# A change to a kernel

A Trainium2 kernel in raw Bass. Each change is traced through the code before it is run; then its result is given, and at the end why.

## The inputs

From the reference program:

~~~python
kernel_name = 'mk_conv_preact_d1_conv_nchw128_13a5b9'
~~~

The reference program's inputs, by name, type and shape:

~~~text
x: float32 [2, 128, 256, 256]
L0_conv_D: float32 [1, 128]
L0_conv_A_re0: float32 [128, 64]
L0_conv_A_im0: float32 [128, 64]
L0_conv_C_re0: float32 [2, 128, 64]
L0_conv_C_im0: float32 [2, 128, 64]
L0_conv_log_dt0: float32 [128]
L0_conv_A_re1: float32 [128, 64]
L0_conv_A_im1: float32 [128, 64]
L0_conv_C_re1: float32 [2, 128, 64]
L0_conv_C_im1: float32 [2, 128, 64]
L0_conv_log_dt1: float32 [128]
~~~

## The kernel

This version passes the check below. Parts that the changes do not touch are left out, as marked.

~~~python
import math
from contextlib import ExitStack
import concourse.bass as bass
from concourse import mybir
ALU = mybir.AluOpType
ACT = mybir.ActivationFunctionType
AX = mybir.AxisListType
F32 = mybir.dt.float32
F16 = mybir.dt.float16
I32 = mybir.dt.int32
BF16 = mybir.dt.bfloat16
P = 128
B, C, L = 2, 128, 256
N = 64
GC = 4
G = C // GC
UNITS = G * B
PAIRS = UNITS * 2
LOW, HIGH = 32, 8
ENT = LOW + HIGH
PART = 16
PARTS = C // PART
STRIPS = 4
SECOND = {"ang": (), "whole": (), "frac": (), "sine": (0, 0, 0), "expo": (1, 1, 2),
          "mod": (2, 3, 3), "prod": (4, 5, 5), "swap": 6, "a": (5, 6), "b": (7, 7), "sum": (8, 8),
          "mode": 10, "rows": 11, "high": 12, "low": 12, "y": 13, "ybc": 14}
LATER = {"ang": (1, 1, 2), "whole": (3, 3, 4), "frac": (3, 4, 5), "sine": (5, 6, 7), "expo": (5, 6, 7),
         "mod": (8, 9, 9), "prod": (10, 11, 12), "swap": 13, "a": (13, 14), "b": (15, 16), "sum": (18, 19),
         "mode": 21, "rows": 22, "high": 23, "low": 24, "y": 25, "ybc": 26}
THIRD_BEGINS = 4
THIRD = {**LATER, "ang": (-4, -3, -3)}
PIECES = ((0, HIGH), (HIGH, HIGH + LOW // 2), (HIGH + LOW // 2, ENT))
U_SCALE = 64.0
T_SCALE = float(2 ** 15)
Z_SCALE = 2.0 ** -15
Y_SCALE = 1.0 / (U_SCALE * T_SCALE * Z_SCALE * T_SCALE)
GN_EPS = 1e-5
TINY = 1e-30
MAGIC = 1.5 * 2 ** 23
TWO_PI = 2.0 * math.pi
# ... lines 41 to 45 left out
SPLIT_LEAD = 3
VAR_LEAD = 4
MEAN_LEAD = 8
STAT_LEAD = 12
ROW = GC * 2 * L
W_COLS = L + 2
def conv_block(nc, x, D, params, coefs, out):
    x_v = x.rearrange("b (g c) (p s) w -> b g p c (s w)", c=GC, s=2)
    out_v = out.rearrange("b (g c) (p s) w -> b g p c (s w)", c=GC, s=2)
    v_dram = nc.dram_tensor("v_rows", [C, 2, 2, 2 * L], F16, kind="Internal")
    ctx = ExitStack()
    with ctx:
        def sb(name, shape, dt=F32, where=ctx):
            return where.enter_context(nc.sbuf_tensor(name, shape, dt))
        def pb(name, shape, where=ctx):
            return where.enter_context(nc.psum_tensor(name, shape, F32))
        def sem(name):
            return ctx.enter_context(nc.semaphore(name))
        x_sb = sb("x_sb", [P, 8, GC, 2 * L])
        W = sb("W", [P, 2, GC * 4, W_COLS], F16)
# ... lines 66 to 71 left out
        negm = sb("negm", [P, 2, 2])
# ... lines 73 to 81 left out
        swap = sb("swap", [P, P])
# ... lines 83 to 86 left out
        osc = sb("osc", [P, 2, ENT * 2 * PART])
        g_a = sb("g_a", [P, 2, 2 * HIGH * 2 * PART])
        g_b = sb("g_b", [P, 2, 2 * HIGH * 2 * PART])
# ... lines 90 to 133 left out
        st_ps = pb("st_ps", [P, 512])
# ... lines 135 to 142 left out
        s_dt = sem("dt_ready")
# ... lines 144 to 150 left out
        s_turn = sem("turned_in_psum")
        s_turned = sem("turned_in_sbuf")
        s_diag = sem("steps_diagonal_ready")
        s_first = sem("first_k_turned_in_psum")
        s_firsted = sem("first_k_imaginary_in_sbuf")
        s_kturn = sem("k_turned_in_psum")
        s_kturned = sem("k_turned_in_sbuf")
        s_as = sem("scalar_statistics_chain")
        x_summed = sem("second_group_summed_over_partitions")
        g_ang = sem("angles_ready")
        g_whole = sem("whole_turns_ready")
        g_frac = sem("fractions_ready")
        g_sine = sem("sines_ready")
        g_expo = sem("exponents_ready")
        g_mod = sem("moduli_ready")
        g_tab = sem("tables_ready")
        g_swap = sem("exchanged_in_psum")
        g_ga = sem("g_a_ready")
        g_gb = sem("g_b_ready")
        g_sum = sem("g_ready")
        g_mode = sem("mode_sums_in_psum")
        g_row = sem("rows_in_sbuf")
        g_l1 = sem("row_scale_chain")
        g_vhi = sem("v_hi_ready")
        g_vlo = sem("v_lo_ready")
        g_vfirst = [sem(f"first_v_rows_stored_axis{a}") for a in range(2)]
        g_vout = sem("v_rows_stored")
        g_yps = sem("y_factor_in_psum")
        g_ybc = sem("y_factor_chain")
        x_loaded = [sem(f"x_loaded{i}") for i in range(8)]
        w_first = [[sem(f"first_axis_loaded_pair{n}_channel{i}") for i in range(2)] for n in range(2)]
# ... lines 182 to 186 left out
        stat_ps = sem("partition_sums_in_psum")
        negm_done = sem("negm_done")
        dev_done = sem("dev_done")
        ve_done = sem("ve_done")
# ... lines 191 to 205 left out
        def x_pair(n):
            c = 2 * (n % 2)
            return x_sb[:, n // 2 % 8, c:c + 2, :]
        def out_count(parts):
            return 16 * STRIPS * parts - 32 if parts else 0
        def second_out(n, i, s):
            where = z_ps[:, s, i] if n == PAIRS - 1 else y_ps[:, i]
            return where[:, L * s:L * s + L]
        def mean_count(gg):
            return (1, None, 4)[gg] if gg < 3 else gg + 2
        def dev_count(gg):
            return gg + 2 if gg < 2 else gg + 3
        def table(buf, c, i):
            return flat(buf, c, i).rearrange("p (e a h) -> p e a h", a=2, h=PART)
        def flat(buf, c, i):
            lo, hi = PIECES[i]
            return buf[:, c % 2, lo * 2 * PART:hi * 2 * PART]
        def high(c):
            return table(osc, c, 0)
        def piece(bank, i):
            lo, hi = PIECES[i]
            return bank[:, 0:(hi - lo) * 2 * PART]
        def first_angles(i):
            return piece((p_turn[:, 0], p_turn[:, 1], p_kturn[:, 0])[i], i)
        def first_exponents(i):
            return piece((gen_ps, p_kturn[:, 1], p_first[:, 1])[i], i)
        def first_place(r):
            return (r - 6) // 4, PART * ((r - 6) % 4)
        def first_rows(rows):
            bank, col = first_place(rows.start)
            return p_first[:, bank, col:col + 2 * PART].rearrange("p (a h) -> p a h", a=2)
        def of_part(rows, c, e):
            of = turned[:, rows, PART * c:PART * c + PART] if c or rows.start >= 10 else first_rows(rows)
            return of.unsqueeze(1).to_broadcast([P, e, 2, PART])
        def per_entry(cols):
            return steps[:, cols].unsqueeze(2).unsqueeze(3).to_broadcast([P, cols.stop - cols.start, 2, PART])
        def angle_operands(c, i):
            lo, hi = PIECES[i]
            rows = slice(2, 4) if i == 0 else slice(0, 2)
            return of_part(rows, c, hi - lo), per_entry(slice(0, HIGH) if i == 0 else slice(lo - HIGH, hi - HIGH))
        def exponent_operands(c, i):
            lo, hi = PIECES[i]
            return of_part(slice(4, 6), c, hi - lo), per_entry(
                slice(LOW, LOW + HIGH) if i == 0 else slice(lo - HIGH, hi - HIGH))
        def factor(c, kind, k):
            r = 6 + 4 * kind + 2 * k
            return of_part(slice(r, r + 2), c, HIGH)
        def g_of(buf, c):
            return buf[:, c % 2, :].rearrange("p (k e a h) -> p k e a h", k=2, e=HIGH, a=2)
        swapped = gen_ps[:, 0:HIGH * 2 * PART].rearrange("p (e a h) -> p e a h", e=HIGH, a=2)
        def timetable(j):
            for c in range(1, PARTS):
                at, r = (SECOND, j) if c == 1 else (THIRD if c == 2 else LATER, j - THIRD_BEGINS - PART * (c - 2))
                if r <= at["ybc"]:
                    yield c, at, r
        def counted(steps_of, r):
            return [i for i, step in enumerate(steps_of) if step == r]
        mode_rows = gen_ps[:, :].rearrange("p (h m) -> p m h", m=2 * HIGH)
        @block.sync
        def _(sp):
            sp.dma_start(a_in[:, :], params).then_inc(s_par, 16)
            def load_x(U):
                sp.dma_start(x_sb[:, U % 8], x_v[U % 2, U // 2]).then_inc(x_loaded[U % 8], 16)
            def w_rows(g, first, last):
                return bass.AP(v_dram, (g * GC * 4 + first) * (2 * L),
                               [[2, P], [2 * L, last - first], [1, W_COLS]])
            def load_w(g):
                sp.dma_start(W[:, g % 2, :, :], w_rows(g, 0, GC * 4)).then_inc(w_loaded[g % 2], 16)
            def store_strip(c, q, done):
                ch = PART * c + PART // 2 * (q % 2)
                sp.dma_start(v_dram.ap()[ch:ch + PART // 2, q // 2].rearrange("h l m -> h (l m)"),
                             v16[32 * q:32 * q + PART // 2, :, :].rearrange("h l m -> h (l m)")).then_inc(done, 16)
            def store_rows(c):
                sp.wait_ge(g_vhi, 2 * c + 2)
                sp.wait_ge(g_vlo, 2 * c + 2)
                for q in range(STRIPS):
                    store_strip(c, q, g_vout)
            sp.dma_start(c_in[:, :, :, :, :].rearrange("p i c a n -> p (i c a n)"), coefs).then_inc(s_c, 16)
            load_x(0)
            load_x(1)
            sp.dma_start(d_bc[:, :], D.partition_broadcast(P)).then_inc(s_dbc, 16)
            for U in range(2, 8):
                load_x(U)
            sp.wait_ge(g_vhi, 2)
            sp.wait_ge(g_vlo, 2)
            for a in range(2):
                store_strip(0, 2 * a, g_vfirst[a])
            for a in range(2):
                store_strip(0, 2 * a + 1, g_vout)
            for a in range(2):
                sp.wait_ge(g_vfirst[a], 16)
                for n in range(2):
                    for i in range(2):
                        row = 4 * (2 * n + i) + 2 * a
                        sp.dma_start(W[:, 0, row:row + 2, :], w_rows(0, row, row + 2)
                                     ).then_inc(w_second[n] if a else w_first[n][i], 16)
            sp.wait_ge(w_second[1], 32)
            load_w(1)
            for U in range(UNITS):
                if U + 8 < UNITS:
                    sp.wait_ge(u_done, 2 * U + 2)
                    sp.wait_ge(t_done, 2 * U + 2)
                    load_x(U + 8)
                if U:
                    sp.wait_ge(y_done, 4 * U)
                    sp.dma_start(out_v[(U - 1) % 2, (U - 1) // 2], t_sb[:, (U - 1) % 4, :, :]
                                 ).then_inc(stored[(U - 1) % 4], 16)
                if U == 6:
                    store_rows(1)
                if U % 8 == 6 and U > 6 and U // 8 + 1 < PARTS:
                    store_rows(U // 8 + 1)
                if U % 2 == 0 and U and U // 2 + 1 < G:
                    sp.wait_ge(s2_done, 4 * U)
                    if U % 8 == 6:
                        sp.wait_ge(g_vout, out_count(U // 8 + 2))
                    load_w(U // 2 + 1)
            sp.wait_ge(y_done, 2 * PAIRS - 2)
            sp.dma_start(out_v[1, G - 1, :, 0:2], t_sb[:, 3, 0:2, :]).then_inc(stored[3], 16)
            for i in range(2):
                sp.wait_ge(y_last, 2 * i + 2)
                sp.dma_start(out_v[1, G - 1, :, 2 + i], t_sb[:, 3, 2 + i, :]).then_inc(stored[3], 16)
            for v in range(4):
                sp.wait_ge(stored[v], 16 * (UNITS // 4) + (32 if v == 3 else 0))
        @block.gpsimd
        def _(pool):
# ... lines 331 to 341 left out
            pool.wait_ge(s_const, 7)
            pool.tensor_copy(swap[:, 0:N], ident[:, N:P]).then_inc(s_const, 1)
            pool.tensor_copy(swap[:, N:P], ident[:, 0:N]).then_inc(s_const, 1)
            pool.tensor_tensor(step_diag[:, :, :], steps[0:PART, 0:ENT].unsqueeze(2).to_broadcast([PART, ENT, PART]),
                               ident[0:PART, 0:PART].unsqueeze(1).to_broadcast([PART, ENT, PART]), ALU.mult
                               ).then_inc(s_diag, 1)
            def tt(out, a, b, op):
                return pool.tensor_tensor(out, a, b, op)
            pool.wait_ge(s_sqr, 2)
            pool.tensor_tensor(kw[:, 2, :], kw[:, 0, :], kw[:, 1, :], ALU.add).then_inc(s_k, 1)
            pool.wait_ge(s_dbc, 16)
            pool.tensor_scalar(d_bc[:, :], d_bc[:, :], 1.0 / U_SCALE, None, ALU.mult).then_inc(s_dscaled, 1)
            pool.wait_ge(s_dscaled, 1)
            def newton(gg):
                q, k = gg % 2, gg % 4
                m, r = negm[:, q, :], u_coef[:, k, 0, :]
                d = d_bc[:, GC * gg:GC * gg + GC].unsqueeze(1).to_broadcast([P, 2, GC])
                def wide(col):
                    return col.unsqueeze(2).to_broadcast([P, 2, GC])
                pool.wait_ge(ve_done, gg + 1)
                pool.tensor_tensor(r0[:, q, :], ve[:, q, :], minus_half[:, :], ALU.pow).then_inc(rec_done, 1)
                pool.wait_ge(rec_done, gg + 1)
                pool.tensor_tensor(nw[:, q, 0:2], r0[:, q, :], r0[:, q, :], ALU.mult).then_inc(nw_done, 1)
                pool.wait_ge(nw_done, gg * 4 + 1)
                pool.tensor_tensor(nw[:, q, 2:4], nw[:, q, 0:2], ve[:, q, :], ALU.mult).then_inc(nw_done, 1)
                pool.wait_ge(nw_done, gg * 4 + 2)
                pool.tensor_scalar(nw[:, q, 4:6], nw[:, q, 2:4], -0.5 * U_SCALE, 1.5 * U_SCALE, ALU.mult, ALU.add
                                   ).then_inc(nw_done, 1)
                pool.wait_ge(nw_done, gg * 4 + 3)
                pool.tensor_tensor(r, nw[:, q, 4:6], r0[:, q, :], ALU.mult).then_inc(nw_done, 1)
                pool.wait_ge(nw_done, gg * 4 + 4)
                pool.tensor_tensor(u_coef[:, k, 1, :], r, m, ALU.mult).then_inc(coef_done, 1)
                pool.tensor_tensor(t_coef[:, k, 0, :, :], d, wide(r), ALU.mult).then_inc(coef_done, 1)
                pool.wait_ge(coef_done, gg * 4 + 2)
                pool.tensor_tensor(t_coef[:, k, 1, :, :], t_coef[:, k, 0, :, :], wide(m), ALU.mult).then_inc(coef_done, 1)
                pool.wait_ge(coef_done, gg * 4 + 3)
                pool.tensor_scalar(t_coef[:, k, 0, :, :], t_coef[:, k, 0, :, :], 1.0, None, ALU.add).then_inc(coef_done, 1)
            def low(n):
                if n >= PAIRS:
                    return
                pool.wait_ge(xh_done, n + 1)
                if n >= 4:
                    pool.wait_ge(s1_done, n - 3)
                pool.tensor_tensor(xl[:, n % 4], u_sb[:, n % 4], xh[:, n % 4], ALU.subtract).then_inc(xl_done, 1)
            def residual(n):
                if n >= PAIRS:
                    return
                U, kk, b = n // 2, n // 4 % 4, n // 2 % 2
                pool.wait_ge(coef_done, 4 * (n // 4) + 4)
                if U >= 4:
                    pool.wait_ge(stored[U % 4], 16 * (U // 4))
                for c in (2 * (n % 2), 2 * (n % 2) + 1):
                    ins = pool.tensor_scalar(t_sb[:, U % 4, c, :], x_sb[:, U % 8, c, :],
                                             t_coef[:, kk, 0, b, c:c + 1], t_coef[:, kk, 1, b, c:c + 1],
                                             ALU.mult, ALU.add)
                ins.then_inc(t_done, 1)
            def angles(c, i):
                pool.wait_ge(g_tab, 3 * c - 3)
                of, by = angle_operands(c, i)
                tt(table(ang, c, i), of, by, ALU.mult).then_inc(g_ang, 1)
            def exponents(c, i):
                pool.wait_ge(g_frac, 3 * c + i + 1)
                of, by = exponent_operands(c, i)
                tt(table(ang, c, i), of, by, ALU.mult).then_inc(g_expo, 1)
            def products(c, i):
                pool.wait_ge(g_mod, 3 * c + i + 1)
                pool.wait_ge(g_sine, 3 * c + i + 1)
                tt(flat(osc, c, i), flat(osc, c, i), flat(ang, c, i), ALU.mult).then_inc(g_tab, 1)
            def part_a(c, k):
                pool.wait_ge(g_tab, 3 * c + 1)
                pool.wait_ge(g_mode, c - 1)
                tt(g_of(g_a, c)[:, k], high(c), factor(c, 0, k), ALU.mult).then_inc(g_ga, 1)
            def part_sum(c, k):
                pool.wait_ge(g_gb, 2 * c + k + 1)
                pool.wait_ge(g_ga, 2 * c + k + 1)
                tt(g_of(g_a, c)[:, k], g_of(g_a, c)[:, k], g_of(g_b, c)[:, k], ALU.add).then_inc(g_sum, 1)
            def tables(j):
                for c, at, r in timetable(j):
                    for i in counted(at["prod"], r):
                        products(c, i)
                    for k in counted(at["a"], r):
                        part_a(c, k)
                    for k in counted(at["sum"], r):
                        part_sum(c, k)
                    for i in counted(at["ang"], r):
                        angles(c, i)
                    for i in counted(at["expo"], r):
                        exponents(c, i)
            pool.wait_ge(g_sum, 2)
            pool.wait_ge(s_turned, 2)
            angles(1, 0)
            angles(1, 1)
            newton(0)
            angles(1, 2)
            pool.wait_ge(g_vlo, 2)
            low(0)
            low(1)
            pool.wait_ge(s_kturn, 1)
            residual(0)
            low(2)
            residual(1)
            residual(2)
            for j in range(PAIRS):
                if j == 1:
                    newton(1)
                if j and j % 4 == 0 and j // 4 + 1 < G:
                    newton(j // 4 + 1)
                low(j + SPLIT_LEAD)
# ... lines 450 to 452 left out
        def _(act):
            junk = u_sb[:, 3].rearrange("p c t q -> p (c t q)").bitcast(BF16)
            passes = [0]
            def whole_pass(out, src, func, of, done, **how):
                if passes[0]:
                    act.wait_ge(s_as, passes[0])
                passes[0] += 1
                act.activation(out, src, func, accum_out=of, **how).then_inc(done, 1)
            def unit_mean(U):
                act.wait_ge(x_loaded[U], 16)
                whole_pass(junk, x_sb[:, U].rearrange("p c w -> p (c w)"), ACT.Copy,
                           st[:, U // 2, 2 * (U % 2):2 * (U % 2) + 1], s_as, scale=1.0 / (GC * 2 * L))
            def unit_mean_of_sums(U):
                act.wait_ge(x_summed, U - 1)
                whole_pass(junk[:, 0:L], st_ps[:, L:2 * L], ACT.Copy, negm[:, 1, U - 2:U - 1], s_as,
                           scale=-1.0 / (GC * 2 * L))
            def unit_squares(U):
                whole_pass(junk, x_sb[:, U].rearrange("p c w -> p (c w)"), ACT.Square,
                           sq[:, U // 2, U % 2:U % 2 + 1], s_as, bias=negm[:, U // 2, U % 2:U % 2 + 1])
            def group_mean(gg):
                act.wait_ge(stat_ps, mean_count(gg))
                act.activation(negm[:, gg, :], st_ps[:, 8 * gg:8 * gg + 4].rearrange("p (u s) -> p u s", s=2)[:, :, 0],
                               ACT.Copy, scale=-1.0).then_inc(negm_done, 1)
                act.wait_ge(negm_done, gg + 1)
            def group_squares(gg):
                act.wait_ge(s_as, passes[0])
                act.activation(st[:, 1 - gg, 4:6], sq[:, gg, :], ACT.Copy, scale=1.0 / (GC * 2 * L)).then_inc(dev_done, 4)
            act.wait_ge(s_par, 16)
            act.activation(kw[:, 0, :], a_re, ACT.Square).then_inc(s_sqr, 1)
            act.activation(kw[:, 1, :], a_im, ACT.Square).then_inc(s_sqr, 1)
            act.wait_ge(s_dt, 1)
            for a in range(2):
                act.activation(xz[:, a * N:a * N + N], a_re[:, a * N:a * N + N], ACT.Copy, scale=dt[:, a:a + 1]
                               ).then_inc(s_xz, 1)
            for half in range(2):
                for a in range(2):
                    act.activation(srcs[:, 4 + a, half, :], a_re[:, a * N:a * N + N], ACT.Copy, scale=dt[:, a:a + 1]
                                   ).then_inc(s_xz, 1)
            unit_mean(0)
            unit_mean(1)
            act.wait_ge(s_tau, 1)
            act.activation(sin1[:, :].rearrange("p (a n) -> p a n", a=2), srcs[:, 0:2, 0, :], ACT.Sin, scale=TWO_PI).then_inc(s_sin, 1)
            act.activation(sinh[:, :].rearrange("p (a n) -> p a n", a=2), srcs[:, 0:2, 0, :], ACT.Sin, scale=math.pi).then_inc(s_sin, 1)
            act.wait_ge(s_sin, 2)
            act.activation(sinh2[:, :], sinh[:, :], ACT.Square).then_inc(s_sin, 1)
            def sines(c, i):
                act.wait_ge(g_frac, 3 * c + i + 1)
                act.activation(flat(osc, c, i), flat(osc, c, i), ACT.Sin, bias=phase_2pi[:, 0:1],
                               scale=-TWO_PI).then_inc(g_sine, 1)
            def moduli(c, i):
                act.wait_ge(g_expo, 3 * c + i + 1)
                act.activation(flat(ang, c, i), flat(ang, c, i) if c else first_exponents(i), ACT.Exp).then_inc(g_mod, 1)
            def variance(gg):
                q = gg % 2
                ps = 8 * ((gg + 1) % 2)
                act.wait_ge(stat_ps, dev_count(gg))
                act.activation(ve[:, q, :], st_ps[:, ps + 4:ps + 6], ACT.Identity, bias=eps_gn[:, 0:1]
                               ).then_inc(ve_done, 1)
            def deviation(gg):
                q = gg % 2
                means = st_ps[:, 8 * q:8 * q + 4].rearrange("p (u s) -> p u s", s=2)[:, :, 0]
                act.wait_ge(stat_ps, mean_count(gg))
                act.activation(negm[:, q, :], means, ACT.Copy, scale=-1.0).then_inc(negm_done, 1)
                act.wait_ge(negm_done, gg)
                for u in range(2):
                    act.activation(sq[:, q, u:u + 1], st[:, q, 2 * u:2 * u + 1], ACT.Square,
                                   bias=negm[:, q, u:u + 1]).then_inc(dev_done, 1)
                act.wait_ge(dev_done, gg * 4 + 2)
                for u in range(2):
                    act.activation(st[:, 1 - q, 4 + u:5 + u], sq[:, q, u:u + 1], ACT.Identity,
                                   bias=st[:, q, 2 * u + 1:2 * u + 2]).then_inc(dev_done, 1)
            def split(n):
                if n >= PAIRS:
                    return
                kk, b = n // 4 % 4, n // 2 % 2
                act.wait_ge(coef_done, 4 * (n // 4) + 1)
                if n >= 4:
                    act.wait_ge(xl_done, n - 3)
                act.activation(u_sb[:, n % 4],
                               x_pair(n).rearrange("p c (s q t) -> p (c s) t q", s=2, t=2),
                               ACT.Identity, bias=u_coef[:, kk, 1, b:b + 1], scale=u_coef[:, kk, 0, b:b + 1]
                               ).then_inc(u_done, 1)
                act.wait_ge(u_done, n + 1)
                if n >= 4:
                    act.wait_ge(s1_done, n - 3)
                act.activation(xh[:, n % 4], u_sb[:, n % 4], ACT.Copy).then_inc(xh_done, 1)
            def z_hi(n):
                if n >= PAIRS:
                    return
                act.wait_ge(s1_done, n + 1)
                if n >= 2:
                    act.wait_ge(s2_done, 2 * n - 2)
                act.activation(zh[:, n % 2], z_ps[:, n % 2].rearrange("p i (a r t) -> p (i a) t r", a=2, t=2)
                               [:, :, ::-1, ::-1], ACT.Copy, scale=Z_SCALE).then_inc(zh_done, 1)
            def tables(j):
                for c, at, r in timetable(j):
                    for i in counted(at["sine"], r):
                        sines(c, i)
                    for i in counted(at["mod"], r):
                        moduli(c, i)
            def turned_rows(first, last, src, done):
                act.activation(turned[:, first:last, PART:P], src[:, 0:(last - first) * P].rearrange(
                    "p (r h) -> p r h", h=P)[:, :, PART:P], ACT.Copy).then_inc(done, 1)
            def doubled(kind):
                act.wait_ge(s_ksrc, kind + 1)
                rows = slice(6 + 4 * kind, 10 + 4 * kind)
                act.activation(srcs[:, rows, 1, :], srcs[:, rows, 0, :], ACT.Copy, scale=1.0 if kind else -1.0
                               ).then_inc(s_kdup, 1)
            group_mean(0)
            unit_squares(0)
            act.wait_ge(s_dconst, 4)
            for i in range(3):
                sines(0, i)
            for i in range(3):
                moduli(0, i)
            for kind in range(2):
                doubled(kind)
            act.wait_ge(s_first, 2)
            act.activation(turned[:, 10:14, 0:PART], p_first[:, 1, 0:4 * PART].rearrange("p (r h) -> p r h", h=PART),
                           ACT.Copy).then_inc(s_firsted, 1)
            unit_mean_of_sums(2)
            unit_squares(1)
            group_squares(0)
            act.wait_ge(s_turn, 1)
            turned_rows(0, 4, p_turn[:, 0], s_turned)
            turned_rows(4, 6, p_turn[:, 1], s_turned)
            variance(0)
            act.wait_ge(s_kturn, 1)
            for kind in range(2):
                turned_rows(6 + 4 * kind, 10 + 4 * kind, p_kturn[:, kind], s_kturned)
            split(0)
            split(1)
            unit_squares(2)
            unit_mean_of_sums(3)
            split(2)
            z_hi(0)
            unit_squares(3)
            group_squares(1)
            for j in range(PAIRS):
                if j and j % 4 == 0 and j // 4 + 1 < G:
                    variance(j // 4 + 1)
                if j == 1:
                    z_hi(j + 1)
                    split(j + SPLIT_LEAD)
                else:
                    split(j + SPLIT_LEAD)
                    z_hi(j + 1)
                if j == 0:
                    variance(1)
                if j == 2:
                    deviation(2)
                if j and j % 4 == 0 and j // 4 + 2 < G:
                    deviation(j // 4 + 2)
                tables(j)
        @block.tensor
        def _(pe):
            def mean_sum(gg):
                q = gg % 2
                if gg == 0:
                    pe.wait_ge(s_as, 2)
                else:
                    pe.wait_ge(agg_done, (gg - 1) * 2)
                if gg:
                    pe.wait_ge(ve_done, gg)
                out, src = (t.rearrange("p (u s) -> p u s", s=2)[:, :, 0:2 if gg else 1]
                            for t in (st_ps[:, 8 * q:8 * q + 4], st[:, q, 0:4]))
                pe.matmul(out, ones[:, :], src, start=True, stop=True).then_inc(stat_ps, 1)
            def dev_sum(gg):
                q = (gg + 1) % 2
                pe.wait_ge(dev_done, gg * 4 + 4)
                pe.matmul(st_ps[:, 8 * q + 4:8 * q + 6], ones[:, :], st[:, q, 4:6], start=True, stop=True
                          ).then_inc(stat_ps, 1)
            def both_sums(gg):
                q = gg % 2
                pe.wait_ge(agg_done, (gg - 1) * 2)
                pe.wait_ge(dev_done, gg * 4)
                pe.matmul(st_ps[:, 8 * q:8 * q + 6], ones[:, :], st[:, q, :], start=True, stop=True
                          ).then_inc(stat_ps, 1)
            def first_product(n):
                if n >= PAIRS:
                    return
                g = n // 4
                if n >= 2 and n % 4 == 0:
                    pe.wait_ge(w_loaded[g % 2], 16 * ((g + 1) // 2))
                pe.wait_ge(xl_done, n + 1)
                if n >= 2:
                    pe.wait_ge(zl_done, n - 1)
                for i in range(2):
                    row = 4 * (2 * (n % 2) + i)
                    if n < 2:
                        pe.wait_ge(w_first[n][i], 16)
                    for t in range(2):
                        n_mm = 0
                        for s in range(2):
                            for u, half in ((xh, 0), (xh, 1), (xl, 0)):
                                ins = pe.matmul(z_ps[:, n % 2, i, L * t:L * t + L], u[:, n % 4, 2 * i + s, t, :],
                                                W[:, g % 2, row + half, s:s + L], start=n_mm == 0, stop=n_mm == 5)
                                n_mm += 1
                ins.then_inc(s1_done, 1)
            def second_product(n):
# ... lines 653 to 657 left out
                for i in range(2):
# ... lines 659 to 670 left out
                    if not last:
                        ins.then_inc(s2_done, 1)
            def keep_clock_up(n):
                for _ in range(n):
                    pe.matmul(y_ps[:, 1, 0:2 * (P - PART)], ident[:, :], turned[:, 0:2, PART:P], start=True, stop=True)
            def keep_clock_up_first(n):
                for _ in range(n):
                    pe.matmul(p_first[:, 0, 0:P], ident[:, :], swap[:, :], start=True, stop=True)
            def x_sum(U):
                pe.wait_ge(x_loaded[U], 16)
                for k in range(GC * 2):
                    ins = pe.matmul(st_ps[:, L:2 * L], ones[:, :], x_sb[:, U, k // 2, L * (k % 2):L * (k % 2) + L],
                                    start=k == 0, stop=k == GC * 2 - 1)
                ins.then_inc(x_summed, 1)
            def times_steps(out, r, i, first_entry):
                lo, hi = PIECES[i]
                for a in range(2):
                    ins = pe.matmul(out.rearrange("p (e a h) -> p e a h", a=2, h=PART)[:, :, a],
                                    srcs[0:PART, r + a].rearrange("p d n -> p (d n)"),
                                    step_diag[:, first_entry:first_entry + hi - lo, :].rearrange("k e h -> k (e h)"),
                                    start=True, stop=True)
                return ins
            def exchange(c):
                pe.wait_ge(g_tab, 3 * c + 1)
                pe.wait_ge(g_ybc, 2 * c)
                pe.matmul(gen_ps[:, 0:HIGH * 2 * PART], swap[:, :], flat(osc, c, 0), start=True, stop=True
                          ).then_inc(g_swap, 1)
            def mode_sums(c):
                half = PART // 2
                low = osc[:, c % 2, HIGH * 2 * PART:].rearrange("p (e a h) -> p e a h", a=2, h=PART)
                pe.wait_ge(g_tab, 3 * c + 3)
                pe.wait_ge(g_sum, 2 * c + 2)
                for h in range(half):
                    for q in range(STRIPS):
                        hh = half * (q % 2) + h
                        ins = pe.matmul(gen_ps[32 * q:32 * q + 32, 2 * HIGH * h:2 * HIGH * h + 2 * HIGH],
                                        low[:, :, q // 2, hh], g_of(g_a, c)[:, :, :, q // 2, hh], start=True, stop=True)
                ins.then_inc(g_mode, 1)
            def y_factor(c):
                pe.wait_ge(g_l1, 4 * c + 4)
                pe.matmul(gen_ps[:, 0:2 * PART], ones[:, :], l1_diag[:, :], start=True, stop=True).then_inc(g_yps, 1)
            def tables(j):
                for c, at, r in timetable(j):
                    if r == at["swap"]:
                        exchange(c)
                    if r == at["mode"]:
                        mode_sums(c)
                    if r == at["y"]:
                        y_factor(c)
            def turn_first(r):
                bank, col = first_place(r)
                return pe.transpose(p_first[:, bank, col:col + PART],
                                    srcs[0:PART, r].rearrange("p d n -> p (d n)"), ident[0:PART, 0:PART])
            def turn(dst, r):
                return pe.transpose(dst, srcs[:, r].rearrange("p d n -> p (d n)"), ident[:, :])
            pe.wait_ge(s_const, 9)
            pe.wait_ge(s_diag, 1)
            pe.wait_ge(s_dt, 1)
            keep_clock_up_first(6)
            pe.wait_ge(s_tau, 1)
            for i in range(3):
                lo, hi = PIECES[i]
                times_steps(first_angles(i), 0 if i else 2, i, lo - HIGH if i else 0).then_inc(g_ang, 1)
            pe.wait_ge(s_xz, 6)
            pe.wait_ge(s_dconst, 5)
            for i in range(3):
                lo, hi = PIECES[i]
                times_steps(first_exponents(i), 4, i, lo - HIGH if i else LOW).then_inc(g_expo, 1)
            mean_sum(0)
            pe.wait_ge(g_frac, 2)
            for r in range(6):
                ins = turn(p_turn[:, r // 4, 128 * (r % 4):128 * (r % 4) + 128], r)
            ins.then_inc(s_turn, 1)
            pe.wait_ge(g_sine, 2)
            pe.wait_ge(negm_done, 1)
            x_sum(2)
            pe.wait_ge(s_kdup, 1)
            for r in range(6, 10):
                ins = turn_first(r)
            ins.then_inc(s_first, 1)
            pe.wait_ge(g_mod, 3)
            exchange(0)
            pe.wait_ge(s_kdup, 2)
            for r in range(10, 14):
                ins = turn_first(r)
            ins.then_inc(s_first, 1)
            mode_sums(0)
            dev_sum(0)
            pe.wait_ge(g_frac, 3)
            for r in range(8):
                ins = turn(p_kturn[:, r // 4, 128 * (r % 4):128 * (r % 4) + 128], 6 + r)
            ins.then_inc(s_kturn, 1)
            pe.wait_ge(ve_done, 1)
            x_sum(3)
            y_factor(0)
            pe.wait_ge(s_turned, 2)
            keep_clock_up(3)
            first_product(0)
            for j in range(PAIRS):
                if j and j % 4 == 0 and j // 4 + 1 < G:
                    if j // 4 + 2 < G:
                        both_sums(j // 4 + 2)
                    else:
                        dev_sum(j // 4 + 1)
                first_product(j + 1)
                if j == 0:
                    dev_sum(1)
                tables(j)
                second_product(j)
                if j == 1:
                    mean_sum(2)
        @block.vector
        def _(dve):
            count = [0]
            def chain(ins):
                count[0] += 1
                ins.then_inc(s_v, 1)
                dve.wait_ge(s_v, count[0])
            def sums(n):
                if n >= PAIRS:
                    return
                U, q, u, c = n // 2, n // 4 % 2, n // 2 % 2, 2 * (n % 2)
                if c == 0:
                    dve.wait_ge(x_loaded[U % 8], 16 * (U // 8) + 16)
                for i in range(2):
                    dve.bn_stats(bst[:, q, u, c + i, :], x_sb[:, U % 8, c + i, :]).then_inc(bn_done, 1)
                if c == 2:
                    dve.wait_ge(bn_done, 2 * (n - 8) + 2)
                    dve.bn_aggr(st[:, q, 2 * u:2 * u + 2], bst[:, q, u].rearrange("p c s -> p (c s)")
                                ).then_inc(agg_done, 1)
            def z_lo(n):
                if n >= PAIRS:
                    return
                k = n % 2
                dve.wait_ge(zh_done, n + 1)
                z_v = z_ps[:, k].rearrange("p i (a r t) -> p (i a) t r", a=2, t=2)
                for s in range(2):
                    ins = dve.scalar_tensor_tensor(zl[:, k, :, s, :], z_v[:, :, 1 - s, ::-1], Z_SCALE,
                                                   zh[:, k, :, s, :], ALU.mult, ALU.subtract)
                ins.then_inc(zl_done, 1)
            def results(n):
                U, ch = n // 2, GC * (n // 4) + 2 * (n % 2)
                dve.wait_ge(t_done, n + 1)
                if n % PART == 0:
                    dve.wait_ge(g_ybc, 2 * (n // PART) + 2)
                if n == PAIRS - 1:
                    for i in range(2):
# ... lines 818 to 830 left out
            def whole_turns(c, i):
                dve.wait_ge(g_ang, 3 * c + i + 1)
                if c:
                    dve.wait_ge(g_mode, c - 1)
                dve.tensor_scalar(flat(osc, c, i), flat(ang, c, i) if c else first_angles(i), phase[:, 0:1], MAGIC,
                                  ALU.add, ALU.add).then_inc(g_whole, 1)
            def fractions(c, i):
                dve.wait_ge(g_whole, 3 * c + i + 1)
                dve.scalar_tensor_tensor(flat(osc, c, i), flat(osc, c, i), MAGIC,
                                         flat(ang, c, i) if c else first_angles(i), ALU.subtract, ALU.subtract
                                         ).then_inc(g_frac, 1)
            def part_b(c, k):
                dve.wait_ge(g_swap, c + 1)
                dve.tensor_tensor(g_of(g_b, c)[:, k], swapped, factor(c, 1, k), ALU.mult).then_inc(g_gb, 1)
            def rows_out(c):
                dve.wait_ge(g_mode, c + 1)
                dve.wait_ge(g_vlo, 2 * c)
                dve.transpose(krow[:, :, :], mode_rows).then_inc(g_row, 1)
                dve.wait_ge(g_row, c + 1)
                dve.tensor_reduce(l1[:, :], krow[:, :, :], AX.XY, ALU.add, apply_absolute_value=True).then_inc(g_l1, 1)
            forward = krow[:, 0:HIGH, :].rearrange("p m b -> p (m b)")[:, ::-1]
            backward = krow[:, HIGH:, :].rearrange("p m b -> p (m b)")
            def rows_high(c):
                dve.wait_ge(g_l1, 4 * c + 1)
# ... lines 855 to 866 left out
            def rows_low(c):
                for d, k in enumerate((forward, backward)):
                    dve.wait_ge(g_vhi, 2 * c + d + 1)
                    dve.scalar_tensor_tensor(v16[:, 1, L * d:L * d + L], k, rl1[:, 0:1], v16[:, 0, L * d:L * d + L],
                                             ALU.mult, ALU.subtract).then_inc(g_vlo, 1)
                dve.tensor_scalar(l1_diag[:, :].rearrange("p (q r) -> p q r", q=STRIPS),
                                  ident[:, :].rearrange("p (q r) -> p q r", q=STRIPS)[:, :, 0:PART // 2], l1[:, 0:1],
                                  None, ALU.mult).then_inc(g_l1, 1)
            def y_scales(c):
                both_axes = gen_ps[:, 0:2 * PART].rearrange("p (a e h) -> p a e h", a=2, e=2)
                half = y_half[:, :].rearrange("p (e h) -> p e h", e=2)
                dve.wait_ge(g_yps, c + 1)
                dve.tensor_scalar(half, both_axes[:, 0], Y_SCALE * (P * T_SCALE) ** 2, None, ALU.mult
                                  ).then_inc(g_ybc, 1)
                dve.wait_ge(g_ybc, 2 * c + 1)
                dve.tensor_tensor(y_bc[:, PART * c:PART * c + PART].rearrange("p (e h) -> p e h", e=2), half,
                                  both_axes[:, 1], ALU.mult).then_inc(g_ybc, 1)
            def tables(j):
                for c, at, r in timetable(j):
                    for k in counted(at["b"], r):
                        part_b(c, k)
                    if r == at["rows"]:
                        rows_out(c)
                    if r == at["high"]:
                        rows_high(c)
                    if r == at["low"]:
                        rows_low(c)
                    if r == at["ybc"]:
                        y_scales(c)
                    for i in counted(at["whole"], r):
                        whole_turns(c, i)
                    for i in counted(at["frac"], r):
                        fractions(c, i)
            w0, w1, w2 = (wk[:, i, :] for i in range(3))
# ... lines 901 to 904 left out
            dve.memset(gen_ps[:, :], 0.0).then_inc(s_dconst, 1)
            def clamp(r, src):
                chain(dve.tensor_scalar(r, src, -87.0, 88.0, ALU.max, ALU.min))
            def exponent(k, r):
                chain(dve.tensor_scalar(k, r, 1.0 / math.log(2.0), MAGIC, ALU.mult, ALU.add))
                chain(dve.tensor_scalar(k, k, MAGIC, None, ALU.subtract))
            def remainder(k, r, part):
                chain(dve.scalar_tensor_tensor(r, k, -part, r, ALU.mult, ALU.add))
            def two_to(power, k):
                chain(dve.tensor_scalar(power.bitcast(I32), k, 127.0, float(2 ** 23), ALU.add, ALU.mult))
            def horner(res, r, f):
                if f == 5040.0:
                    ins = dve.tensor_scalar(res, r, 1.0 / f, None, ALU.mult)
                else:
                    ins = dve.scalar_tensor_tensor(res, res, 1.0 / f, r, ALU.add, ALU.mult)
                count[0] += 1
                ins.then_inc(s_v, 1)
            def horner_ready():
                dve.wait_ge(s_v, count[0])
# ... lines 924 to 930 left out
            for f in (5040.0, 720.0, 120.0, 24.0, 6.0, 2.0, 1.0):
                horner(dt[:, :], dr, f)
                horner_ready()
            dve.scalar_tensor_tensor(dt[:, :], dt[:, :], 1.0, dt_pow[:, :], ALU.add, ALU.mult).then_inc(s_dt, 1)
            dve.wait_ge(s_dt, 1)
            for a in range(2):
                cols = slice(a * N, a * N + N)
# ... lines 938 to 946 left out
            halves = tau[:, :, :].rearrange("p l (a n) -> p (l a) n", a=2).unsqueeze(2).to_broadcast([P, 4, 2, N])
            dve.tensor_scalar(srcs[:, 0:4], halves, 0.5, None, ALU.min).then_inc(s_tau, 1)
            rden = kw[:, 3, :]
            b_re, b_im, e_re, e_im = (kw[:, i, :] for i in range(4, 8))
# ... lines 951 to 983 left out
            def both(row):
                return row.unsqueeze(1).to_broadcast([P, 2, 2 * N])
# ... lines 986 to 1005 left out
            for i in range(3):
                dve.wait_ge(g_mod, i + 1)
                dve.tensor_tensor(flat(osc, 0, i), flat(osc, 0, i), flat(ang, 0, i), ALU.mult).then_inc(g_tab, 1)
            dve.wait_ge(s_first, 1)
            dve.wait_ge(g_tab, 1)
            for k in range(2):
                dve.tensor_tensor(g_of(g_a, 0)[:, k], high(0), factor(0, 0, k), ALU.mult).then_inc(g_ga, 1)
            dve.wait_ge(s_firsted, 1)
            part_b(0, 0)
            part_b(0, 1)
            for k in range(2):
                dve.wait_ge(g_gb, k + 1)
                dve.tensor_tensor(g_of(g_a, 0)[:, k], g_of(g_a, 0)[:, k], g_of(g_b, 0)[:, k], ALU.add).then_inc(g_sum, 1)
            rows_out(0)
            rows_high(0)
# ... lines 1021 to 1035 left out
_INS = ["x", "L0_conv_D"]
_PARAMS = ["L0_conv_A_re0", "L0_conv_A_re1", "L0_conv_A_im0", "L0_conv_A_im1"]
def kernel(**inputs):
# ... lines 1039 to 1050 left out
    for name in _INS + ["params", "coefs"]:
        a = laid[name]
        arrays[f"in_{name}"] = a
        args.append(nc.dram_tensor(f"in_{name}", a.shape, mybir.dt.from_np(a.dtype), kind="ExternalInput").ap())
    out = nc.dram_tensor("out", (B, C, L, L), F32, kind="ExternalOutput").ap()
# ... lines 1056 to 1060 left out
~~~

## The check

Each version is built for the chip and then run in the instruction-level simulator with its race detector on. The run must end, and the outputs must be finite and agree with the reference within bounds. A version can fail by a data race, a semaphore race, a deadlock, NaN or inf, wrong values, a read of memory that it has not written, or a refusal by the build. The simulator fills memory that was never written with NaN and refuses most reads of bytes that still belong to an earlier tile. The race detector takes semaphore waits and drains, with what follows from them, as order. Queue order serves between TensorE's matmuls and transposes, except in the row-tile case below; on another engine it does not order a compute instruction's write after an earlier compute instruction's read, whatever the distance. It also counts as data races, when nothing orders them, two engines on one PSUM bank and 32-partition quadrant, reads included; two matmuls from different row tiles of one tiling mode into one bank and quadrant; and two Pool instructions in which different Q7 cores both read or both write the same 16 partitions, the cores being counted from each operand's start partition. A wait on an engine's compute instruction covers its earlier compute instructions. Most reads of SBUF or PSUM bytes last written under another tensor's name are refused, padding included.

## Change 1, to the kernel above

~~~diff
--- before.py
+++ after.py
@@ -165,6 +165,7 @@
         g_mod = sem("moduli_ready")
         g_tab = sem("tables_ready")
         g_swap = sem("exchanged_in_psum")
+        g_moved = sem("exchanged_in_g_b")
         g_ga = sem("g_a_ready")
         g_gb = sem("g_b_ready")
         g_sum = sem("g_ready")
@@ -212,9 +213,9 @@
             where = z_ps[:, s, i] if n == PAIRS - 1 else y_ps[:, i]
             return where[:, L * s:L * s + L]
         def mean_count(gg):
-            return (1, None, 4)[gg] if gg < 3 else gg + 2
+            return 2 * gg + 1 if gg < 3 else gg + 3
         def dev_count(gg):
-            return gg + 2 if gg < 2 else gg + 3
+            return 2 * gg + 2 if gg < 2 else gg + 4
         def table(buf, c, i):
             return flat(buf, c, i).rearrange("p (e a h) -> p e a h", a=2, h=PART)
         def flat(buf, c, i):
@@ -280,6 +281,12 @@
                 sp.wait_ge(g_vlo, 2 * c + 2)
                 for q in range(STRIPS):
                     store_strip(c, q, g_vout)
+            def exchange(c):
+                sp.wait_ge(g_tab, 3 * c + 1)
+                sp.wait_ge(g_sum, 2 * (c - 1))
+                for to, of in ((slice(0, N), slice(N, P)), (slice(N, P), slice(0, N))):
+                    sp.dma_start(g_b[to, c % 2, 0:HIGH * 2 * PART], osc[of, c % 2, 0:HIGH * 2 * PART]
+                                 ).then_inc(g_moved, 16)
             sp.dma_start(c_in[:, :, :, :, :].rearrange("p i c a n -> p (i c a n)"), coefs).then_inc(s_c, 16)
             load_x(0)
             load_x(1)
@@ -310,6 +317,8 @@
                     sp.wait_ge(y_done, 4 * U)
                     sp.dma_start(out_v[(U - 1) % 2, (U - 1) // 2], t_sb[:, (U - 1) % 4, :, :]
                                  ).then_inc(stored[(U - 1) % 4], 16)
+                if U % 8 == 0 and U and U // 8 + 1 < PARTS:
+                    exchange(U // 8 + 1)
                 if U == 6:
                     store_rows(1)
                 if U % 8 == 6 and U > 6 and U // 8 + 1 < PARTS:
@@ -412,7 +421,7 @@
                 pool.wait_ge(g_mode, c - 1)
                 tt(g_of(g_a, c)[:, k], high(c), factor(c, 0, k), ALU.mult).then_inc(g_ga, 1)
             def part_sum(c, k):
-                pool.wait_ge(g_gb, 2 * c + k + 1)
+                pool.wait_ge(g_gb, 2 * c + 2 - k)
                 pool.wait_ge(g_ga, 2 * c + k + 1)
                 tt(g_of(g_a, c)[:, k], g_of(g_a, c)[:, k], g_of(g_b, c)[:, k], ALU.add).then_inc(g_sum, 1)
             def tables(j):
@@ -422,19 +431,17 @@
                     for k in counted(at["a"], r):
                         part_a(c, k)
                     for k in counted(at["sum"], r):
-                        part_sum(c, k)
+                        part_sum(c, 1 - k)
                     for i in counted(at["ang"], r):
                         angles(c, i)
                     for i in counted(at["expo"], r):
                         exponents(c, i)
-            pool.wait_ge(g_sum, 2)
-            pool.wait_ge(s_turned, 2)
-            angles(1, 0)
-            angles(1, 1)
             newton(0)
-            angles(1, 2)
             pool.wait_ge(g_vlo, 2)
             low(0)
+            pool.wait_ge(s_turned, 2)
+            for i in range(3):
+                angles(1, i)
             low(1)
             pool.wait_ge(s_kturn, 1)
             residual(0)
@@ -463,7 +470,7 @@
                 whole_pass(junk, x_sb[:, U].rearrange("p c w -> p (c w)"), ACT.Copy,
                            st[:, U // 2, 2 * (U % 2):2 * (U % 2) + 1], s_as, scale=1.0 / (GC * 2 * L))
             def unit_mean_of_sums(U):
-                act.wait_ge(x_summed, U - 1)
+                act.wait_ge(x_summed, 1)
                 whole_pass(junk[:, 0:L], st_ps[:, L:2 * L], ACT.Copy, negm[:, 1, U - 2:U - 1], s_as,
                            scale=-1.0 / (GC * 2 * L))
             def unit_squares(U):
@@ -471,8 +478,11 @@
                            sq[:, U // 2, U % 2:U % 2 + 1], s_as, bias=negm[:, U // 2, U % 2:U % 2 + 1])
             def group_mean(gg):
                 act.wait_ge(stat_ps, mean_count(gg))
-                act.activation(negm[:, gg, :], st_ps[:, 8 * gg:8 * gg + 4].rearrange("p (u s) -> p u s", s=2)[:, :, 0],
-                               ACT.Copy, scale=-1.0).then_inc(negm_done, 1)
+                if gg:
+                    act.wait_ge(x_summed, 1)
+                units = 1 if gg else 2
+                act.activation(negm[:, gg, 0:units], st_ps[:, 8 * gg:8 * gg + 4].rearrange("p (u s) -> p u s", s=2)
+                               [:, 0:units, 0], ACT.Copy, scale=-1.0).then_inc(negm_done, 1)
                 act.wait_ge(negm_done, gg + 1)
             def group_squares(gg):
                 act.wait_ge(s_as, passes[0])
@@ -513,7 +523,7 @@
                 means = st_ps[:, 8 * q:8 * q + 4].rearrange("p (u s) -> p u s", s=2)[:, :, 0]
                 act.wait_ge(stat_ps, mean_count(gg))
                 act.activation(negm[:, q, :], means, ACT.Copy, scale=-1.0).then_inc(negm_done, 1)
-                act.wait_ge(negm_done, gg)
+                act.wait_ge(negm_done, gg + 1)
                 for u in range(2):
                     act.activation(sq[:, q, u:u + 1], st[:, q, 2 * u:2 * u + 1], ACT.Square,
                                    bias=negm[:, q, u:u + 1]).then_inc(dev_done, 1)
@@ -565,23 +575,24 @@
                 sines(0, i)
             for i in range(3):
                 moduli(0, i)
+            unit_squares(1)
             for kind in range(2):
                 doubled(kind)
+            group_squares(0)
             act.wait_ge(s_first, 2)
             act.activation(turned[:, 10:14, 0:PART], p_first[:, 1, 0:4 * PART].rearrange("p (r h) -> p r h", h=PART),
                            ACT.Copy).then_inc(s_firsted, 1)
-            unit_mean_of_sums(2)
-            unit_squares(1)
-            group_squares(0)
+            variance(0)
             act.wait_ge(s_turn, 1)
             turned_rows(0, 4, p_turn[:, 0], s_turned)
             turned_rows(4, 6, p_turn[:, 1], s_turned)
-            variance(0)
+            unit_mean(2)
+            split(0)
             act.wait_ge(s_kturn, 1)
             for kind in range(2):
                 turned_rows(6 + 4 * kind, 10 + 4 * kind, p_kturn[:, kind], s_kturned)
-            split(0)
             split(1)
+            group_mean(1)
             unit_squares(2)
             unit_mean_of_sums(3)
             split(2)
@@ -608,13 +619,13 @@
         def _(pe):
             def mean_sum(gg):
                 q = gg % 2
-                if gg == 0:
-                    pe.wait_ge(s_as, 2)
+                if gg < 2:
+                    pe.wait_ge(s_as, 3 * gg + 2)
                 else:
                     pe.wait_ge(agg_done, (gg - 1) * 2)
                 if gg:
                     pe.wait_ge(ve_done, gg)
-                out, src = (t.rearrange("p (u s) -> p u s", s=2)[:, :, 0:2 if gg else 1]
+                out, src = (t.rearrange("p (u s) -> p u s", s=2)[:, 0:1 if gg == 1 else 2, 0:1 if gg < 2 else 2]
                             for t in (st_ps[:, 8 * q:8 * q + 4], st[:, q, 0:4]))
                 pe.matmul(out, ones[:, :], src, start=True, stop=True).then_inc(stat_ps, 1)
             def dev_sum(gg):
@@ -700,6 +711,8 @@
                 low = osc[:, c % 2, HIGH * 2 * PART:].rearrange("p (e a h) -> p e a h", a=2, h=PART)
                 pe.wait_ge(g_tab, 3 * c + 3)
                 pe.wait_ge(g_sum, 2 * c + 2)
+                if c > 1:
+                    pe.wait_ge(g_ybc, 2 * c)
                 for h in range(half):
                     for q in range(STRIPS):
                         hh = half * (q % 2) + h
@@ -711,7 +724,7 @@
                 pe.matmul(gen_ps[:, 0:2 * PART], ones[:, :], l1_diag[:, :], start=True, stop=True).then_inc(g_yps, 1)
             def tables(j):
                 for c, at, r in timetable(j):
-                    if r == at["swap"]:
+                    if r == at["swap"] and c == 1:
                         exchange(c)
                     if r == at["mode"]:
                         mode_sums(c)
@@ -725,25 +738,22 @@
                 return pe.transpose(dst, srcs[:, r].rearrange("p d n -> p (d n)"), ident[:, :])
             pe.wait_ge(s_const, 9)
             pe.wait_ge(s_diag, 1)
-            pe.wait_ge(s_dt, 1)
-            keep_clock_up_first(6)
             pe.wait_ge(s_tau, 1)
             for i in range(3):
                 lo, hi = PIECES[i]
                 times_steps(first_angles(i), 0 if i else 2, i, lo - HIGH if i else 0).then_inc(g_ang, 1)
+            mean_sum(0)
             pe.wait_ge(s_xz, 6)
             pe.wait_ge(s_dconst, 5)
             for i in range(3):
                 lo, hi = PIECES[i]
                 times_steps(first_exponents(i), 4, i, lo - HIGH if i else LOW).then_inc(g_expo, 1)
-            mean_sum(0)
             pe.wait_ge(g_frac, 2)
             for r in range(6):
                 ins = turn(p_turn[:, r // 4, 128 * (r % 4):128 * (r % 4) + 128], r)
             ins.then_inc(s_turn, 1)
-            pe.wait_ge(g_sine, 2)
-            pe.wait_ge(negm_done, 1)
-            x_sum(2)
+            pe.wait_ge(g_sine, 3)
+            keep_clock_up_first(7)
             pe.wait_ge(s_kdup, 1)
             for r in range(6, 10):
                 ins = turn_first(r)
@@ -754,17 +764,17 @@
             for r in range(10, 14):
                 ins = turn_first(r)
             ins.then_inc(s_first, 1)
+            dev_sum(0)
             mode_sums(0)
-            dev_sum(0)
             pe.wait_ge(g_frac, 3)
             for r in range(8):
                 ins = turn(p_kturn[:, r // 4, 128 * (r % 4):128 * (r % 4) + 128], 6 + r)
             ins.then_inc(s_kturn, 1)
-            pe.wait_ge(ve_done, 1)
+            mean_sum(1)
             x_sum(3)
             y_factor(0)
             pe.wait_ge(s_turned, 2)
-            keep_clock_up(3)
+            keep_clock_up(2)
             first_product(0)
             for j in range(PAIRS):
                 if j and j % 4 == 0 and j // 4 + 1 < G:
@@ -840,8 +850,15 @@
                                          flat(ang, c, i) if c else first_angles(i), ALU.subtract, ALU.subtract
                                          ).then_inc(g_frac, 1)
             def part_b(c, k):
-                dve.wait_ge(g_swap, c + 1)
-                dve.tensor_tensor(g_of(g_b, c)[:, k], swapped, factor(c, 1, k), ALU.mult).then_inc(g_gb, 1)
+                if c < 2:
+                    dve.wait_ge(g_swap, c + 1)
+                    exchanged = swapped
+                else:
+                    dve.wait_ge(g_moved, 32 * (c - 1))
+                    exchanged = g_of(g_b, c)[:, 0]
+                    if k == 0:
+                        dve.wait_ge(g_gb, 2 * c + 1)
+                dve.tensor_tensor(g_of(g_b, c)[:, k], exchanged, factor(c, 1, k), ALU.mult).then_inc(g_gb, 1)
             def rows_out(c):
                 dve.wait_ge(g_mode, c + 1)
                 dve.wait_ge(g_vlo, 2 * c)
@@ -884,7 +901,7 @@
             def tables(j):
                 for c, at, r in timetable(j):
                     for k in counted(at["b"], r):
-                        part_b(c, k)
+                        part_b(c, 1 - k)
                     if r == at["rows"]:
                         rows_out(c)
                     if r == at["high"]:
~~~

### Trace

1. The diff, in order.
- New semaphore `g_moved`.
- `mean_count` and `dev_count` get new formulas over `stat_ps`.
- SP gets `exchange(c)`: two SBUF-to-SBUF DMAs from `osc` piece 0 to `g_b`, called at U%8==0.
- Pool: `part_sum` order and counts, and a prologue with `newton(0)` first and `angles(1,i)` after `low(0)`. The wait on `g_sum` 2 goes.
- ACT: `x_summed` count, `group_mean(1)` with one unit, `deviation` wait, prologue order, `unit_mean(2)`.
- PE: `mean_sum` columns and waits, a `g_ybc` wait in `mode_sums`, PE exchange only for c=1 in the loop, prologue order, `x_sum(2)` gone.
- DVE: `part_b` reads `g_b` for c≥2, in order k=1, 0.

2. `stat_ps` in PE order: mean_sum(0)=1, dev_sum(0)=2, mean_sum(1)=3, dev_sum(1) at j=0 =4, mean_sum(2) at j=1 =5, both_sums(3) at j=4 =6, both_sums(4)=7, up to both_sums(31)=34 and dev_sum(31) at j=120 =35. `mean_count` gives 1, 3, 5, then 6 for group 3. `dev_count` gives 2, 4, then 6 for group 2 and 35 for group 31. All agree.

3. `s_as`: unit_mean(0),(1) give 1, 2. unit_squares(0),(1) give 3, 4. unit_mean(2) gives 5, unit_squares(2) 6, unit_mean_of_sums(3) 7, unit_squares(3) 8. `mean_sum(1)` waits for 3·1+2=5, which is exactly unit_mean(2), the writer of `st[:,1,0:1]`. The PE source is only column 0 of `st[:,1]`, so no unwritten column is read. `group_mean(1)` reads `st_ps[:,8:9]` and writes `negm[:,1,0:1]`; unit_mean_of_sums(3) writes `negm[:,1,1:2]`. unit_squares(2) runs after the wait on `negm_done` 2, and unit_squares(3) waits for `s_as` 7. `deviation(2)` brings `negm_done` to 3 and waits for gg+1=3. Counts hold.

4. Could PE and ACT meet in the `st_ps` bank? The removed `negm_done` 1 wait guarded group_mean(0). The next PE write there is now dev_sum(0), behind `dev_done` 4, which ACT raises after group_mean(0). variance(0) reads; mean_sum(1) waits `ve_done` 1. x_sum(3) follows on the PE queue, and group_mean(1) waits both `stat_ps` 3 and `x_summed` 1. The next write is dev_sum(1), behind `dev_done` 8, after unit_mean_of_sums(3). The Trainium skill's PSUM page makes any two engines on one bank and quadrant a collision, reads included; these waits cover each pair.

5. Prologue cycles. PE mean_sum(0) needs `s_as` 2, and ACT reaches it with x loads, `s_par` and `s_dt` only. ACT group_mean(0) needs `stat_ps` 1. PE `g_sine` 3 needs sines(0,i), fed by DVE fractions and PE angles already issued. ACT group_squares(0) precedes its wait on `s_first` 2; PE posts that before dev_sum(0). variance(0) then gets 2. split(0) needs newton(0), which now waits only for `ve_done` 1. mean_sum(1) needs unit_mean(2), which precedes split(0). No cycle among these.

6. `keep_clock_up_first(7)` writes `p_first[:,0,0:128]`. The exponent piece lies in `p_first[:,1]`, and turn_first(6..9) overwrites bank 0 later on the queue. DVE reads after `s_first` 1. `swap` is covered by `s_const` 9. Harmless.

7. Pool loses `g_sum` 2. Can its later `g_sum`, `g_tab` or `g_ang` increments mix with those of DVE or PE? It waits for `g_vlo` 2 before the angles; rows_low(0) follows rows_out(0), which follows `g_mode` 1, for which PE waited `g_sum` 2. Covered transitively. Angles need `turned` rows 0:4, behind `s_turned` 2. One question stays: whether the omitted DVE lines 1021 to 1035 call whole_turns(1,i) before rows_low(0), since the angles now sit behind `g_vlo` 2. Those lines are left out and no guess is made. Likewise any storage shared by `xh` or `u_sb[:,0]` with setup buffers is not printed; split(0) now precedes `s_kturn`.

8. DMA exchange. U=8 gives c=2, U=48 gives c=7, U=56 gives 8, excluded. Data: partitions 0:64 take 64:128 and the reverse, columns 0:256, equal to the `swap` matmul on `flat(osc,c,0)`. Both operands are SBUF, 1 KiB per partition, fp32, no cast, legal on SP. Reads wait `g_tab` 3c+1, i.e. products(c,0). `g_b[:,c%2]` was last read by part_sum(c-2), and `g_sum` 2(c-1) covers both sums; those waited on `g_gb`, so the old DVE writes are covered too.

9. `g_moved`: two DMAs give 32 per part, and DVE waits 32(c-1): 32 for c=2, 192 for c=7. The Trainium skill's DMA page warns that in-flight DMAs sharing a semaphore may fill one another's count. Within a part the wait is for the full sum. Could exchange(c+1) be in flight before DVE's wait for c? SP first waits `y_done` 32c, results up to n=16c-1, while part_b(c) runs at j=16c-13 and 16c-12. For c=2: j=19 and 20 against n=31. DVE has passed by then. Closed by `sp.wait_ge(y_done, 4 * U)`.

10. Does SP arrive in time? At U=8 it waits for results(15). products(2,0) is at j=14, DVE's wait at j=19. For c=7: `y_done` 192 is n=95, products at j=94, part_b at j=99. No circular wait. The load at U=8 needs `u_done` 18, from split(17) at j=14.

11. `part_b` at c≥2: r=15 runs k=1, reading `g_b` half 0 and writing half 1, `g_gb` 2c+1. r=16 runs k=0 in place after waiting for 2c+1, so the earlier read is ordered. part_sum(c,1) waits 2c+1, part_sum(c,0) waits 2c+2; `g_ga` 2c+2 is reached at r=14, before r=18. For c=1, `swapped` is still intact, with (7,7) and (8,8).

12. Buffer reuse. whole_turns(c) overwrites `osc[:,c%2]` at r=3; DMA c-2 was awaited by DVE itself in part_b(c-2). For c=4: j=39 against j=19. `gen_ps`: the `g_ybc` 2c wait lost with the PE exchange reappears in mode_sums for c>1, and mode_sums(1) inherits it from exchange(1). y_scales(c-1) lands at r=10, mode at r=21.

13. `st[:,1,0]` gets a new early ACT writer. bn_aggr for group 3 comes at pair 13; the placement of its call is partly left out, but z_lo on DVE requires `zh_done`, raised after z_hi(0), which is behind PE's first_product(0), after mean_sum(1). With STAT_LEAD 12, pair 13 falls in j=1.

14. Weighing: no printed line yields a fault. The riskiest new access is the DMA write into `g_b` and the in-place product over it, closed by `sp.wait_ge(g_sum, 2 * (c - 1))`, `g_moved` 32(c-1) and `g_gb` 2c+1. The residual risk lies in the unprinted DVE prologue order and storage sharing. The forecast is a pass.

Verdict before the run: it passes the check (chance of passing: 82 in 100).

### Result

The version passed the check. It also gave the right result on a Trainium2 chip.

## Why change 1 passed

A near version failed with a data race:

~~~text
PsumBankConflict: PSUM bank conflict (core 0): Activation READ(st_ps) and the earlier PE WRITE(st_ps) both use PSUM bank 6, partitions 0-31, and nothing orders them: the earlier instruction is PE instruction #85 and engine Activation is only synchronized with PE instructions through #77.
Prior Instruction I-3908 :  PE Matmult out=[dt.float32@st_ps_set+256:[[512, 128], [1, 256]]] in=[dt.float32@x_sb_set+7936:[[16384, 128], [1, 256]], dt.float32@ones_set:[[128, 128], [1, 128]]] start_tensor_calc=False stop_tensor_calc=True tile_size=(128, 128) tile_position=(0, 0)  update:S[second_group_summed_over_partitions]++1
[cut]
~~~

From that version to this one:

~~~diff
--- before.py
+++ after.py
@@ -479,4 +479,6 @@
             def group_mean(gg):
                 act.wait_ge(stat_ps, mean_count(gg))
+                if gg:
+                    act.wait_ge(x_summed, 1)
                 units = 1 if gg else 2
                 act.activation(negm[:, gg, 0:units], st_ps[:, 8 * gg:8 * gg + 4].rearrange("p (u s) -> p u s", s=2)
~~~

The riskiest place is `group_mean(1)`. ACT reads column 8 of `st_ps` after `act.wait_ge(stat_ps, mean_count(gg))`, a wait for 3, met by `mean_sum(1)`. PE goes straight on to `x_sum(3)`, whose 8 matmuls write columns 256 to 511 of the same PSUM bank. The columns are disjoint, but the check counts two engines on one bank and quadrant as a race, and the Trainium skill's page on PSUM bank collisions says a different address in the same bank and quadrant still collides.

The passing version adds `if gg: act.wait_ge(x_summed, 1)`. The last matmul of `x_sum(3)` raises that semaphore, so the read starts after all eight writes. The next PE write there is `dev_sum(1)`, held by `dev_done` 8, which follows ACT's reads.

The near version lacks only that wait. Its message names a PE write at `st_ps_set+256` from `x_sb_set+7936`: 3·2048 + 7·256 = 7936, the last matmul of `x_sum(3)`. ACT is synchronized through PE instruction #77 and the write is #85, eight later, so #77 is `mean_sum(1)`. The message does not name the ACT line; the diff makes it `group_mean(1)`. The near version on a chip: not run.

The trace in hindsight. The forecast was right. Step 4 decided it: it puts `x_sum(3)` behind `mean_sum(1)` on PE and has group_mean(1) wait for both `stat_ps` 3 and `x_summed` 1, the exact line the near version lacks. Recounted: `stat_ps` reaches 35 with `dev_sum(31)`, `s_as` is 5 at `unit_mean(2)`, and `g_moved` is 32 for c=2 and 192 for c=7, with `part_b` at j=19 and j=99. Step 14 ranks the `g_b` exchange as riskiest, though the near version shows how thin the `st_ps` order is. Steps 7 and 13 rested partly on left-out lines, the DVE prologue and the place of the `sums` calls; the pass settles those doubts for the simulator, and a right result was also seen on the chip.

To carry over. When a reordered prologue lets one engine read a PSUM bank while PE goes on to further matmuls into other columns of it, check that the reader waits for the last of those matmuls, not only for the one that made its data, or that PE waits for the read before them.
